# A change to a kernel

A Trainium2 kernel in raw Bass. Each change is traced through the code before it is run; then its result is given, and at the end why.

## The inputs

From the reference program:

~~~python
kernel_name = 'mk_adaln_d1_jaxref_r8_c929d4'
~~~

The reference program's inputs, by name, type and shape:

~~~text
L0_attn_x: float32 [16, 256, 128]
L0_attn_ln1_w: float32 [128]
L0_attn_Wq: float32 [128, 128]
L0_attn_Wk: float32 [128, 128]
L0_attn_Wv: float32 [128, 128]
L0_attn_rel_bias: float32 [32, 16]
L0_attn_scale: float32 [16]
L0_attn_Wo: float32 [128, 128]
L0_attn_ln2_w: float32 [128]
L0_attn_W1: float32 [128, 512]
L0_attn_W2: float32 [512, 128]
L0_ffn_gate_w: float32 [32, 128]
L0_ffn_w1: float32 [32, 128, 96]
L0_ffn_w3: float32 [32, 128, 96]
L0_ffn_w2: float32 [32, 96, 128]
L0_ffn_e_bias: float32 [32]
L0_c: float32 [16, 128]
L0_wmod: float32 [128, 768]
~~~

## The kernel

This version passes the check below. Parts that the changes do not touch are left out, as marked.

~~~python
from contextlib import ExitStack
import numpy as np
import concourse.bass as bass
from concourse import mybir
ALU = mybir.AluOpType
ACT = mybir.ActivationFunctionType
F32 = mybir.dt.float32
BF16 = mybir.dt.bfloat16
I32 = mybir.dt.int32
U32 = mybir.dt.uint32
AX_X = mybir.AxisListType.X
RMAX = bass.bass_isa.ReduceOp.max
P = 128
NB, SEQ, D = 16, 256, 128
TPB = SEQ // P
NT = NB * TPB
H, HD = 16, 8
HID = 512
NBUCKET, MAXDIST = 32, 128
NE, TOPK, INNER = 32, 4, 96
LN_EPS, RMS_EPS, KQ_EPS = 1e-5, 1e-6, 1e-6
MASKED = -1e30
SAFE = 80.0
RL = 3 * P
UNITS = H // 2
HW = SEQ + P
UW = 2 * HW
SLOT = 64
REGION = NB * SEQ + P
DUMMY = NE * REGION
# ... lines 31 to 36 stand in the diff
    out = np.zeros((NBUCKET, RL), np.float32)
    exact = NBUCKET // 2
    for d in range(1, SEQ):
# ... lines 40 to 46 left out
def build(nc, x, ln1_w, Wq, Wk, Wv, rel_bias, scale, Wo, ln2_w, W1, W2, gate_w, w1, w3, w2, e_bias, c, wmod,
          onehot, out):
    ctx = ExitStack()
    with ctx:
        def sb(name, shape, dt=F32):
            return ctx.enter_context(nc.sbuf_tensor(name, shape, dt))
        def sem(name):
# ... lines 54 to 61 left out
        ident = sb("ident", [P, P])
        identb = sb("identb", [P, P], BF16)
        tri = sb("tri", [P, P], BF16)
        onesb = sb("onesb", [P, P], BF16)
# ... lines 66 to 70 left out
        w1s = sb("w1s", [P, HID])
        w2s = sb("w2s", [P, HID // P, D])
# ... lines 73 to 75 left out
        gateT = sb("gateT", [P, NE])
# ... lines 77 to 87 left out
        modb = sb("modb", [P, NB, 4, D])
        X = sb("X", [P, NT, D])
        Y = sb("Y", [P, NT, D])
# ... lines 91 to 93 left out
        stats = sb("stats", [P, NT, 6])
        mean = sb("mean", [P, NT])
        var = sb("var", [P, NT])
        rstd = sb("rstd", [P, NT])
        st1 = sb("st1", [P, NT])
        st2 = sb("st2", [P, NT])
        XH = sb("XH", [P, TPB, D])
# ... lines 101 to 109 left out
        NARG = 2 * TPB * H + TPB
        arg = sb("arg", [P, NARG])
        rs = sb("rs", [P, NARG])
        nt1 = sb("nt1", [P, NARG])
        nt2 = sb("nt2", [P, NARG])
        em = sb("em", [P, TPB])
        L = [sb(f"L{i}", [P, UW]) for i in range(2)]
        LM = sb("LM", [P, UW])
        PR = [sb(f"PR{i}", [P, UW]) for i in range(4)]
        YT = sb("YT", [P, H // 4, SEQ])
        rden = sb("rden", [P, TPB, H])
        YN = sb("YN", [P, TPB, D])
        YNT = sb("YNT", [P, SEQ])
        mT = [YT[:, 2 * i, :] for i in range(2)]
        YS = [YT[:, 2 * i + 1, :].rearrange("p (t d) -> p t d", t=TPB) for i in range(2)]
        hid = [sb(f"hid{i}", [P, HID // P, SEQ]) for i in range(2)]
        zt = XH
        hid_flat = [hid[i][:, :, :].rearrange("p c t -> p (c t)") for i in range(2)]
        mrow = hid_flat[1][0:NB, 0:4 * D].rearrange("b (m d) -> b m d", m=4)
# ... lines 129 to 136 stand in the diff
        top = sb("top", [P, TPB, 8])
        topi = sb("topi", [P, TPB, 8], U32)
        OH = sb("OH", [P, TPB, TOPK, NE])
        OHT = sb("OHT", [P, TPB, TOPK, NE])
        maskb = sb("maskb", [P, TPB, NE], BF16)
        seen = sb("seen", [P, NE], BF16)
# ... lines 143 to 149 stand in the diff
        cnt = sb("cnt", [P, NE])
        cnti = sb("cnti", [P, NE], I32)
        ntile = sb("ntile", [P, NE])
# ... lines 153 to 156 left out
        ge2 = sb("ge2", [P, 2, NE])
        tv = sb("tv", [P, 4])
        treg = sb("treg", [1, 4, P], I32)
# ... lines 160 to 166 stand in the diff
        aa = [QKN[:, 0:XG * INNER], QKR[:, 0:XG * INNER]]
        aT = [hid[1][:, 0:2, :].rearrange("p a b -> p (a b)"), YT[:, 2:4, :].rearrange("p a b -> p (a b)")]
        yo = [hid[1][:, 2:4, :].rearrange("p a b -> p (a b)"), YT[:, 0:2, :].rearrange("p a b -> p (a b)")]
        gidx = [sb(f"gidx{i}", [P, TOPK], I32) for i in range(2)]
        G = [SLOTS[:, i, :, :].rearrange("p a b -> p (a b)").bitcast(F32)[:, 0:TOPK * D]
             .rearrange("p (k d) -> p k d", k=TOPK) for i in range(2)]
        acc = [sb(f"acc{i}", [P, D]) for i in range(2)]
        PS = ctx.enter_context(nc.psum_tensor("PS", [P, 8, 512], F32))
        names = """ld_c ld_x ld_w ld_b ld_e pool_c pool_s pool_n credit
            sc_act sc_dve sc_pe md_pe md_dve wr_mod ld_mod gt_pe gt_dve dr_pe dr_dve wr_dist rep_dist ld_bias bias0
            dve_s ln_ready flag_ready x_stats
            xh_ready xt_done hT_ready qkv_done sq_done ss_ready rs_done v_ready qn_done parts slots_ready qkt_done
# ... lines 179 to 185 stand in the diff
        s = {n: sem(n) for n in names}
        block = ctx.enter_context(nc.Block())
        def bank(b, n=512, m=0):
            return PS[:, b, m:m + n]
        def settle(eng):
            eng.sem_inc(s["settled"], 1)
        class Steps:
            def __init__(self, eng, name, start=0, alone=False):
                self.eng, self.sem, self.n, self.at, self.alone = eng, s[name], start, 0, alone
            def __call__(self, ins):
                ins.then_inc(self.sem, 1)
                self.n += 1
                return ins
            def wait(self):
                self.eng.wait_ge(self.sem, self.at + self.n)
                if self.alone:
                    settle(self.eng)
        def rsqrt(eng, step, y, a, t1, t2, fused=True):
            step(eng.tensor_scalar(y.bitcast(I32), a.bitcast(I32), -0.5, float(0x5f3759df), ALU.mult, ALU.add))
            for _ in range(3):
                step.wait()
                step(eng.tensor_tensor(t1, y, y, ALU.mult))
                step.wait()
                if fused:
                    step(eng.scalar_tensor_tensor(t2, t1, -0.5, a, ALU.mult, ALU.mult))
                    step.wait()
                    last = step(eng.scalar_tensor_tensor(y, t2, 1.5, y, ALU.add, ALU.mult))
                else:
                    step(eng.tensor_tensor(t2, t1, a, ALU.mult))
                    step.wait()
                    step(eng.tensor_scalar(t1, t2, -0.5, 1.5, ALU.mult, ALU.add))
# ... lines 217 to 240 stand in the diff
            return tok(buf, b, t).rearrange("p a d -> p (a d)")
        @block.sync
        def _(sp):
            for dst, src in ((csb[:, :], c), ):
                sp.dma_start(dst, src).then_inc(s["ld_c"], 16)
            sp.dma_start(modb[:, 0:2, :, :].rearrange("p a b d -> p (a b d)")[:, 0:6 * D], wmod).then_inc(s["ld_c"], 16)
            sp.dma_start(relb[:, :], rel_bias).then_inc(s["ld_b"], 16)
            sp.dma_start(oneh[:, :], onehot).then_inc(s["ld_b"], 16)
            sp.dma_start(scol[:, :], scale.rearrange("(h a) -> h a", a=1)).then_inc(s["ld_b"], 16)
            sp.dma_start(srow[:, :], scale.rearrange("(a h) -> a h", a=1).to_broadcast([P, H])).then_inc(s["ld_b"], 16)
            xv = x.rearrange("b (t p) d -> p (b t) d", p=P)
            for i in range(4):
                sp.dma_start(X[:, i * 8:(i + 1) * 8, :], xv[:, i * 8:(i + 1) * 8, :]).then_inc(s["ld_x"], 16)
            for dst, src in ((wqkv[:, 0:D], Wq), (wqkv[:, D:2 * D], Wk), (wqkv[:, 2 * D:], Wv), (wo[:, :], Wo),
                             (w1s[:, :], W1), (w2s[:, :, :], W2.rearrange("(c p) d -> p c d", p=P)),
                             (ln1[:, :], ln1_w.rearrange("(p a) -> p a", a=1)),
                             (ln2[:, :], ln2_w.rearrange("(p a) -> p a", a=1)), (gate[:, :], gate_w),
                             (ebias[:, :], e_bias.rearrange("(a e) -> a e", a=1).to_broadcast([P, NE])),
                             (w2e[:, :, :], w2.rearrange("e i d -> i e d"))):
                sp.dma_start(dst, src).then_inc(s["ld_w"], 16)
# ... lines 261 to 263 left out
            sp.dma_start(dist_rep, dist_row.rearrange("h (a l) -> h a l", a=1).to_broadcast([H, P, RL])).then_inc(s["rep_dist"], 16)
            sp.wait_ge(s["rep_dist"], 16)
            for h in range(H):
                for n, w in ((0, SEQ), (1, P)):
                    src = bass.AP(dist_rep.tensor, h * P * RL + P - 1, [[RL - 1, P], [1, w]])
                    at = (h % 2) * HW + (SEQ if n else 0)
                    sp.dma_start(BIAS[:, h // 2, at:at + w], src).then_inc(s["ld_bias"], 16)
# ... lines 271 to 281 left out
            sp.dma_start(xs[DUMMY:DUMMY + P, :], zeros).then_inc(s["zero_done"], 16)
            sp.wait_ge(s["rows_ready"], 1)
            with sp.Fori(0, NE) as e:
                row = sp.value_load(rowi[0:1, bass.ds(e, 1)], min_val=0, max_val=DUMMY - P)
                sp.dma_start(xs[bass.ds(row, P), :], zeros).then_inc(s["zero_done"], 16)
            sp.wait_ge(s["zero_done"], 16 * (NE + 1))
            sp.wait_ge(s["scat0"], 16 * NT * TOPK // 2)
            sp.wait_ge(s["scat1"], 16 * NT * TOPK // 2)
            sp.wait_ge(s["t_ready"], 1)
            rows_of = treg[0:1, 2:4, :].rearrange("p a b -> p (a b)")
            def load_pair(i, buf):
                rows = load_many(mybir.EngineType.SP, rows_of, i * XG, DUMMY)
                for j in range(2 * XG):
                    sp.dma_start(xg[buf + j // XG][:, (j % XG) * P:(j % XG + 1) * P],
                                 xs[bass.ds(rows[j], P), :]).then_inc(s[f"x_rows{buf + j // XG}"], 16)
# ... lines 297 to 312 left out
            for par in range(2):
                sp.wait_ge(s[f"ost{par}"], 16 + 16 * NT // 2)
        @block.gpsimd
        def _(pool):
# ... lines 317 to 342 left out
            pool.sem_inc(s["hr_ready"], 2)
# ... lines 344 to 368 left out
            def row_max(b, units):
                with pool.If(big == 1):
                    for u in units:
                        pool.wait_ge(s["g_in"], b * UNITS + u + 1)
                        settle(pool)
                        pool.partition_all_reduce(LM[:, :], L[u % 2][:, :], P, RMAX).then_inc(s["g_max"], 1)
# ... lines 375 to 383 left out
            sequence(0, 0)
            with pool.Fori(0, (NB - 2) // 2) as two:
                b = two * 2 + 1
# ... lines 387 to 403 stand in the diff
                    pool.wait_ge(s["y_ev"], i + par + 1 + 2)
                    settle(pool)
                    pool.dma_start(ys[bass.ds((i + par) * XG * P, XG * P), :].rearrange("(j p) d -> p j d", p=P),
                                   yo[par].rearrange("p (j d) -> p j d", j=XG)).then_inc(s["yst"], 16)
                    pool.wait_ge(s["yst"], 16 * (i + par) + 16)
                    pool.sem_inc(s["y_free"], 1)
            pool.wait_ge(s["pos_all"], 1)
            with pool.Fori(0, NT // 2) as two:
                n = two * 2
                for par in range(2):
                    pool.wait_ge(s["g_free"], n + par + 1)
                    settle(pool)
                    pool.tensor_copy(gidx[par][:, :], POS[:, bass.ds((n + par) * TOPK, TOPK)]).then_inc(s["pool_g"], 1)
                    pool.wait_ge(s["pool_g"], n + par + 1)
                    settle(pool)
                    for k in range(TOPK):
                        pool.indirect_dma_start(out=G[par][:, k, :], out_offset=None, in_=ys,
                                                in_offset=bass.IndirectOffsetOnAxis(ap=gidx[par][:, k:k + 1], axis=0)
                                                ).then_inc(s[f"gsem{par}"], 16)
        @block.scalar
        def _(act):
            act.sem_inc(s["qkt_act"], 2)
            act.sem_inc(s["exp_done"], 2)
            act.sem_inc(s["ynt_ready"], 1)
            act.sem_inc(s["y_ready"], 1)
            act.wait_ge(s["ld_c"], 32)
            act.activation(cth[:, :], csb[:, :], ACT.Tanh, scale=0.5).then_inc(s["sc_act"], 1)
            def make_hT(b, par):
# ... lines 432 to 435 left out
                act.activation(hsq[:, :], bank(CTX, SEQ, SEQ), ACT.Square, bias=c0, scale=a).then_inc(s["hT_ready"], 1)
# ... lines 437 to 448 left out
            def qk_half(b, par, qk):
                act.wait_ge(s["qkt_done"], b * 4 + 2 * qk + 1)
                act.activation(QKT[par][:, qk, :, 0:P], bank(PRE).bitcast(BF16).rearrange("p (u t) -> p u t", u=UNITS),
                               ACT.Copy).then_inc(s["qkt_act"], 1)
            def exp(b, u):
# ... lines 454 to 456 left out
                act.activation(PR[u % 4][:, :], L[u % 2][:, :], ACT.Exp).then_inc(s["exp_done"], 1)
            def context(b, half):
                act.wait_ge(s["pv_done"], b * 4 + 2 * half + 2 + 2)
                act.activation(YT[:, 2 * half:2 * half + 2, :].rearrange("p g t -> p (g t)"), bank(CTX + half),
                               ACT.Copy).then_inc(s["yt_ready"], 1)
            def yn_T(b):
                act.wait_ge(s["o4_done"], b + 1)
                act.activation(YNT[:, :], bank(CTX, SEQ), ACT.Copy).then_inc(s["ynt_ready"], 1)
            def y_out(b):
                act.wait_ge(s["o5_done"], b + 1 + 2)
                act.activation(tok(Y, b, 0, TPB), bank(CTX + 1, SEQ).rearrange("p (t d) -> p t d", t=TPB),
                               ACT.Copy).then_inc(s["y_ready"], 1)
# ... lines 469 to 501 left out
            sequence(0, 0, first=True)
            with act.Fori(0, (NB - 4) // 2) as two:
                b = two * 2 + 1
                sequence(b, 1)
                sequence(b + 1, 0)
            sequence(NB - 3, 1)
            sequence(NB - 2, 0, last_two=True)
# ... lines 509 to 531 stand in the diff
                act.activation(sg[par].rearrange("p (a b i) -> p a b i", a=2, b=2),
                               PS[:, 2 + 2 * par:4 + 2 * par, 0:4 * INNER]
                               .rearrange("p a (b g i) -> p a b g i", b=2, g=2)[:, :, :, 0, :],
                               ACT.Silu).then_inc(s["sg_act"], 1)
            def a_T(i, par):
                act.wait_ge(s["at_pe"], i + 1)
                act.wait_ge(s["y_pe"], i + 1)
                act.activation(aT[par][0:INNER, :], PS[0:INNER, 2 + 2 * par, :], ACT.Copy).then_inc(s["at_act"], 1)
            act.sem_inc(s["at_act"], 2)
            with act.Fori(0, XSTEPS // 2) as two:
                i = two * 2
# ... lines 543 to 547 left out
        def _(pe):
            pe.sem_inc(s["pv_done"], 2)
            pe.sem_inc(s["o5_done"], 2)
            pe.sem_inc(s["xt_done"], 1)
            pe.wait_ge(s["pool_c"], 1)
            pe.wait_ge(s["sc_dve"], 1)
            pe.transpose(bank(0, NB), cth[:, :], ident[0:NB, 0:NB]).then_inc(s["sc_pe"], 1)
# ... lines 555 to 558 left out
            pe.matmul(PS[0:NB, 2, :], scT[:, :], wm[:, 2 * D:6 * D], start=True, stop=True).then_inc(s["md_pe"], 1)
# ... lines 560 to 562 left out
            pe.transpose(bank(4, NE), gate[:, :], ident[0:NE, 0:NE]).then_inc(s["gt_pe"], 1)
# ... lines 564 to 592 left out
            def scores(b, par, u):
# ... lines 594 to 597 left out
                at = S_A if u % 2 == 0 else S_B
# ... lines 599 to 669 left out
            x_T(0, first=True)
# ... lines 671 to 675 left out
            sequence(0, 0, first=True)
            with pe.Fori(0, (NB - 4) // 2) as two:
                b = two * 2 + 1
# ... lines 679 to 681 left out
            sequence(NB - 2, 0, last_two=True)
            sequence(NB - 1, 1, last=True, last_two=True)
            ctx_T(NB - 1)
# ... lines 685 to 731 stand in the diff
            for j in range(4):
                last = pe.matmul(PS[0:1, 1, j * P:(j + 1) * P], tv[:, j:j + 1], ident[:, :], start=True, stop=True)
            last.then_inc(s["tv_pe"], 1)
# ... lines 735 to 738 left out
            def rows_T(i, buf, turn):
                pe.wait_ge(s[f"x_rows{buf}"], 16 * XG * (turn + 1))
                pe.wait_ge(s["xt_ev"], i + 1)
                for j in range(XG):
                    last = pe.transpose(bank(buf % 2, P, j * P), xg[buf][:, j * P:(j + 1) * P], ident[:, :])
                last.then_inc(s["xt_pe"], 1)
            def gate_up(i, par, experts):
# ... lines 746 to 748 left out
                settle(pe)
# ... lines 750 to 760 left out
            def down(i, par, experts):
# ... lines 762 to 764 left out
                for j, e in enumerate(experts):
                    last = pe.matmul(bank(6 + par, P, j * P), aT[par][0:INNER, j * P:(j + 1) * P], w2f[:, bass.ds(e * D, D)],
                                     start=True, stop=True)
                last.then_inc(s["y_pe"], 1)
            pe.sem_inc(s["y_pe"], 2)
            rows_T(0, 0, 0)
            rows_T(1, 1, 0)
            with pe.Fori(0, XSTEPS // 4) as four:
# ... lines 773 to 781 left out
                        down(i + par, par, ex[par * XG:(par + 1) * XG])
        @block.vector
        def _(dve):
# ... lines 785 to 791 stand in the diff
            dve.sem_inc(s["y_free"], 2)
            dve.sem_inc(s["g_free"], 2)
            for n in range(2):
                dve.sem_inc(s[f"ost{n}"], 16)
# ... lines 796 to 830 left out
            dve.tensor_copy(gateT[:, :], bank(4, NE)).then_inc(s["gt_dve"], 1)
# ... lines 832 to 851 left out
            dve.sem_inc(s["x_stats"], 1)
# ... lines 853 to 881 left out
            def split(b):
# ... lines 883 to 890 left out
                dve.tensor_tensor(qr[0], qn[0], slot(0, 0)[:, :, 0, :], ALU.subtract).then_inc(s["parts"], 1)
                dve.wait_ge(s["parts"], b * 6 + 2)
                dve.tensor_tensor(qr[1], qn[1], slot(1, 1)[:, :, 0, :], ALU.subtract).then_inc(s["parts"], 1)
# ... lines 894 to 907 left out
            def add(b, u):
# ... lines 909 to 911 left out
                at = S_A if u % 2 == 0 else S_B
# ... lines 913 to 915 left out
                with dve.If(big == 1):
# ... lines 917 to 920 left out
                    dve.tensor_tensor(m[:, :, P:SEQ], m[:, :, P:SEQ], m[:, :, SEQ:], ALU.max).then_inc(s["g_dve"], 1)
                    dve.wait_ge(s["g_dve"], b * UNITS + u + 1)
                    dve.tensor_tensor(v[:, :, 0:SEQ], v[:, :, 0:SEQ], m[:, :, 0:SEQ], ALU.subtract)
                    dve.tensor_tensor(v[:, :, SEQ:], v[:, :, SEQ:], m[:, :, P:SEQ], ALU.subtract).then_inc(s["l_ready"], 1)
                with dve.Else():
                    plus_bias().then_inc(s["l_ready"], 1)
            def normalize(b):
# ... lines 928 to 931 left out
                dve.tensor_tensor(YN[:, :, :].rearrange("p t (h d) -> p t h d", d=HD), v[:, :, :, 0:HD],
                                  rden[:, :, :].unsqueeze(3).to_broadcast([P, TPB, H, HD]), ALU.mult).then_inc(s["o3_done"], 1)
# ... lines 934 to 960 left out
            sequence(0, 0, first=True)
            with dve.Fori(0, (NB - 4) // 2) as two:
                b = two * 2 + 1
# ... lines 964 to 970 left out
            row_stats(dve, st, Y)
            mean_var(dve, st)
            st.wait()
            st(dve.tensor_tensor(st1[:, :], mean[:, :], mean[:, :], ALU.mult))
            st.wait()
            st(dve.scalar_tensor_tensor(var[:, :], st1[:, :], RMS_EPS, var[:, :], ALU.add, ALU.add))
            st.wait()
# ... lines 978 to 1032 stand in the diff
                step(dve.tensor_tensor(sel[:, :, :], score[:, :, :], ebias[:, :].unsqueeze(1).to_broadcast([P, TPB, NE]), ALU.add))
                step.wait()
                settle(dve)
# ... lines 1036 to 1038 left out
                step.wait()
                settle(dve)
                for t in range(TPB):
# ... lines 1042 to 1052 stand in the diff
                dve.tensor_reduce(maskb[:, :, :], OH[:, :, :, :].rearrange("p t k e -> p t e k"), AX_X, ALU.max
                                  ).then_inc(s["r_mask"], 1)
                dve.tensor_scalar(IDX[:, bass.ds(b * TPB * TOPK, TPB * TOPK)], ids, 0.0, None, ALU.add)
                step(dve.tensor_tensor(OHT[:, :, :, :], OH[:, :, :, :],
                                       score[:, :, :].unsqueeze(2).to_broadcast([P, TPB, TOPK, NE]), ALU.mult))
                step.wait()
                step(dve.tensor_reduce(rk[:, :], oht, AX_X, ALU.add))
                step.wait()
                step(dve.tensor_reduce(wsum[:, :], rk[:, :].rearrange("p (t k) -> p t k", t=TPB), AX_X, ALU.add))
                step.wait()
                step(dve.reciprocal(wsum[:, :], wsum[:, :]))
                step.wait()
# ... lines 1065 to 1089 stand in the diff
            dve.scalar_tensor_tensor(rowi[:, :], iota_e[0:1, :], float(REGION), cnt[0:1, :], ALU.mult, ALU.add
                                     ).then_inc(s["rows_ready"], 1)
            st(dve.tensor_scalar(cnti[:, :], cnt[:, :], float(P - 1), None, ALU.add))
# ... lines 1093 to 1099 left out
            st(dve.tensor_tensor(tstart[:, :], tend[:, :], ntile[:, :], ALU.subtract))
# ... lines 1101 to 1104 left out
            st(dve.tensor_tensor(ge2[:, :, :], ge[:, :, :], ntile[:, :].unsqueeze(1).to_broadcast([P, 2, NE]), ALU.mult))
            st(dve.tensor_reduce(tv[:, 0:2], ge[:, :, :], AX_X, ALU.add))
# ... lines 1107 to 1116 left out
            dve.tensor_scalar(tv[:, 0:2], tv[:, 0:2], float(NE - 1), None, ALU.min).then_inc(s["tv_ready"], 1)
# ... lines 1118 to 1155 left out
            with dve.Fori(0, NT // 2) as two:
                n2 = two * 2
                for par in range(2):
                    n = n2 + par
                    dve.wait_ge(s[f"gsem{par}"], n2 * (TOPK * 8) + 16 * TOPK)
# ... lines 1161 to 1168 left out
                    dve.sem_inc(s["g_free"], 1)
# ... lines 1170 to 1196 left out
~~~

## The check

Each version is built for the chip and then run in the instruction-level simulator with its race detector on. The run must end, and the outputs must be finite and agree with the reference within bounds. A version can fail by a data race, a semaphore race, a deadlock, NaN or inf, wrong values, a read of memory that it has not written, or a refusal by the build. The simulator fills memory that was never written with NaN and refuses most reads of bytes that still belong to an earlier tile.

## Change 1, to the kernel above

~~~diff
--- before.py
+++ after.py
@@ -31,6 +31,7 @@
 XTILES = NT * TOPK + NE
 XG = 4
 XSTEPS = XTILES // XG
+GROUP = 4
 S_A, S_B = 0, 2
 PRE, CTX = 4, 6
 def bucket_one_hot():
@@ -129,8 +130,8 @@
         mtmp = hid_flat[1][0:NB, 4 * D:6 * D].rearrange("b (m d) -> b m d", m=2)
         oneh = hid_flat[0][0:NBUCKET, 0:RL]
         drow = hid_flat[0][0:H, RL:2 * RL]
-        H2 = [hid[i][:, 0, :].rearrange("p (t d) -> p t d", t=TPB) for i in range(2)]
-        H2T = [hid[i][:, 1, :] for i in range(2)]
+        H2 = [PR[i][:, 0:SEQ].rearrange("p (t d) -> p t d", t=TPB) for i in range(GROUP)]
+        H2T = [PR[i][:, SEQ:2 * SEQ] for i in range(2)]
         th = sb("th", [P, TPB, NE])
         score = sb("score", [P, TPB, NE])
         sel = sb("sel", [P, TPB, NE])
@@ -143,7 +144,11 @@
         rank = sb("rank", [P, TPB, NE])
         rk = sb("rk", [P, TPB * TOPK])
         wsum = sb("wsum", [P, TPB])
-        posi = [sb(f"posi{i}", [P, TPB * TOPK], I32) for i in range(2)]
+        posi = [sb(f"posi{i}", [P, TPB * TOPK], I32) for i in range(GROUP)]
+        mean_g = sb("mean_g", [P, GROUP * TPB])
+        rstd_g = sb("rstd_g", [P, GROUP * TPB])
+        var_g = sb("var_g", [P, GROUP * TPB])
+        tg = [sb(f"tg{i}", [P, GROUP * TPB]) for i in range(3)]
         IDX = sb("IDX", [P, NT * TOPK])
         RK = sb("RK", [P, NT * TOPK])
         WT = sb("WT", [P, NT * TOPK])
@@ -160,7 +165,7 @@
         rowi = sb("rowi", [1, NE], I32)
         POS = sb("POS", [P, NT * TOPK], I32)
         BIG = V[0][:, :, :, :].rearrange("p t h s -> p (t h s)")
-        zeros = hid[0][:, 2, 0:P]
+        zeros = L[0][:, 0:P]
         xg = [PR[i][:, 0:XG * P] for i in range(4)]
         xgT = [V[1][:, i, :, :].rearrange("p h s -> p (h s)") for i in range(2)]
         sg = [L[i][:, 0:XG * INNER] for i in range(2)]
@@ -179,7 +184,7 @@
             qkt_act qkt_dve qk_done l_ready g_max g_in g_dve exp_done pv_done yt_ready o2_done o3_done o4_done
             ynt_ready o5_done y_ready
             c_s ys_staged m_t m_tev m_hid relu_act relu_dve m_z z_done x_done
-            r_s h2_ready r_t r_tev r_lg r_th r_mask r_rank r_evac pos_ready
+            m_s rt_s rg_s h2_free h2_ready r_t r_tev r_lg r_th r_mask r_rank r_evac pos_ready
             d_s cnt_pe zero_ready zero_done x_meta x_rows0 x_rows1 x_rows2 x_rows3 sc_done tv_pe tv_ready rows_ready t_ready w_free
             xt_pe xt_ev gu_pe sg_act a_dve at_pe at_act y_pe y_ev yst y_free pos_all settled hr_ready
             idx_in gsem0 gsem1 acc_s acc_ready g_free ost0 ost1 e_s scat0 scat1 pool_g""".split()
@@ -217,24 +222,23 @@
                     step.wait()
                     last = step(eng.tensor_tensor(y, y, t1, ALU.mult))
             return last
-        def mean_var(dve, step):
+        def mean_var(dve, step, n=NT, mean=mean, var=var, tmp=rstd, st1=st1, st2=st2):
             step.wait()
-            step(dve.tensor_tensor(st1[:, :], stats[:, :, 1], stats[:, :, 4], ALU.add))
-            step(dve.tensor_tensor(st2[:, :], stats[:, :, 1], stats[:, :, 4], ALU.subtract))
-            step(dve.tensor_tensor(rstd[:, :], stats[:, :, 2], stats[:, :, 5], ALU.add))
+            step(dve.tensor_tensor(st1[:, 0:n], stats[:, 0:n, 1], stats[:, 0:n, 4], ALU.add))
+            step(dve.tensor_tensor(st2[:, 0:n], stats[:, 0:n, 1], stats[:, 0:n, 4], ALU.subtract))
+            step(dve.tensor_tensor(tmp[:, 0:n], stats[:, 0:n, 2], stats[:, 0:n, 5], ALU.add))
             step.wait()
-            step(dve.tensor_scalar(mean[:, :], st1[:, :], 0.5, None, ALU.mult))
-            step(dve.scalar_tensor_tensor(st2[:, :], st2[:, :], 0.25, st2[:, :], ALU.mult, ALU.mult))
+            step(dve.tensor_scalar(mean[:, 0:n], st1[:, 0:n], 0.5, None, ALU.mult))
+            step(dve.scalar_tensor_tensor(st2[:, 0:n], st2[:, 0:n], 0.25, st2[:, 0:n], ALU.mult, ALU.mult))
             step.wait()
-            step(dve.scalar_tensor_tensor(var[:, :], rstd[:, :], 1.0 / D, st2[:, :], ALU.mult, ALU.add))
+            step(dve.scalar_tensor_tensor(var[:, 0:n], tmp[:, 0:n], 1.0 / D, st2[:, 0:n], ALU.mult, ALU.add))
         def load_many(engine, table, at, top):
             return nc.values_load_multi_w_load_instructions(table[:, bass.ds(at, 8)], engines=[engine], min_val=0,
                                                             max_val=top)[1]
         def row_stats(dve, step, src):
-            with dve.Fori(0, NT) as n:
-                dve.bn_stats(stats[:, bass.ds(n, 1), :].rearrange("p a s -> p (a s)"),
-                             src[:, bass.ds(n, 1), :].rearrange("p a d -> p (a d)")).then_inc(step.sem, 1)
-            step.n += NT
+            for n in range(NT):
+                last = dve.bn_stats(stats[:, n, :], src[:, n, :])
+            step(last)
         def tok(buf, b, t=0, n=1):
             return buf[:, bass.ds(b * TPB + t, n), :]
         def tok1(buf, b, t):
@@ -387,17 +391,24 @@
                 sequence(b, 1)
                 sequence(b + 1, 0)
             sequence(NB - 1, 1, last=True)
-            with pool.Fori(0, NB // 2) as two:
-                b = two * 2
-                for par in range(2):
-                    pool.wait_ge(s["pos_ready"], b + par + 1)
+            def scatter(g, first=False):
+                for j in range(GROUP):
+                    b = g * GROUP + j
+                    pool.wait_ge(s["pos_ready"], b + 1)
                     settle(pool)
                     for t in range(TPB):
                         for k in range(TOPK):
                             pool.indirect_dma_start(
                                 out=xs, out_offset=bass.IndirectOffsetOnAxis(
-                                    ap=posi[par][:, t * TOPK + k:t * TOPK + k + 1], axis=0),
-                                in_=H2[par][:, t, :], in_offset=None).then_inc(s[f"scat{par}"], 16)
+                                    ap=posi[j][:, t * TOPK + k:t * TOPK + k + 1], axis=0),
+                                in_=H2[j][:, t, :], in_offset=None).then_inc(s[f"scat{j % 2}"], 16)
+                    if not first or j > 0:
+                        pool.wait_ge(s[f"scat{(j + 1) % 2}"], (g * GROUP + j + 1) // 2 * (TPB * TOPK * 16))
+                        pool.sem_inc(s["h2_free"], 1)
+            pool.sem_inc(s["h2_free"], GROUP)
+            scatter(0, first=True)
+            with pool.Fori(1, NB // GROUP) as g:
+                scatter(g)
             with pool.Fori(0, XSTEPS // 2) as two:
                 i = two * 2
                 for par in range(2):
@@ -509,23 +520,27 @@
             sequence(NB - 1, 1, last=True, last_two=True)
             yn_T(NB - 1)
             y_out(NB - 1)
-            with act.Fori(0, NB // 2) as two:
-                b = two * 2
-                for par in range(2):
-                    act.wait_ge(s["m_t"], b + par + 1)
-                    act.activation(mT[par], bank(par, SEQ), ACT.Copy).then_inc(s["m_tev"], 1)
-                for par in range(2):
-                    act.wait_ge(s["m_hid"], b + par + 1)
-                    act.activation(hid[par][:, 0:2, :].rearrange("p c t -> p (c t)"), bank(2 + 2 * par),
-                                   ACT.Relu).then_inc(s["relu_act"], 1)
-            with act.Fori(0, NB // 2) as two:
-                b = two * 2
-                for par in range(2):
-                    act.wait_ge(s["r_t"], b + par + 1)
-                    act.activation(H2T[par], bank(4 * par, SEQ), ACT.Copy).then_inc(s["r_tev"], 1)
-                    act.wait_ge(s["r_lg"], b + par + 1)
-                    act.activation(th[:, :, :].rearrange("p t e -> p (t e)"), bank(4 * par + 1, TPB * NE),
-                                   ACT.Tanh, scale=0.5).then_inc(s["r_th"], 1)
+            def group(g, mlp=True, route=True):
+                for j in range(GROUP):
+                    m, r, par = g * GROUP + j, (g - 1) * GROUP + j, j % 2
+                    if mlp:
+                        act.wait_ge(s["m_t"], m + 1)
+                        act.activation(mT[par], bank(0, SEQ), ACT.Copy).then_inc(s["m_tev"], 1)
+                    if route:
+                        act.wait_ge(s["r_t"], r + 1)
+                        act.activation(H2T[par], bank(4, SEQ), ACT.Copy).then_inc(s["r_tev"], 1)
+                    if mlp:
+                        act.wait_ge(s["m_hid"], m + 1)
+                        act.activation(hid[par][:, 0:2, :].rearrange("p c t -> p (c t)"), bank(1),
+                                       ACT.Relu).then_inc(s["relu_act"], 1)
+                    if route:
+                        act.wait_ge(s["r_lg"], r + 1)
+                        act.activation(th[:, :, :].rearrange("p t e -> p (t e)"), bank(5, TPB * NE),
+                                       ACT.Tanh, scale=0.5).then_inc(s["r_th"], 1)
+            group(0, route=False)
+            with act.Fori(1, NB // GROUP) as g:
+                group(g)
+            group(NB // GROUP, mlp=False)
             def silu(i, par):
                 act.wait_ge(s["gu_pe"], i + 1)
                 act.wait_ge(s["a_dve"], i + 1)
@@ -685,47 +700,51 @@
             yn_T(NB - 1)
             y_out(NB - 1, 1)
             pe.wait_ge(s["y_ready"], NB + 1)
-            with pe.Fori(0, NB // 2) as two:
-                b = two * 2
-                for par in range(2):
-                    pe.wait_ge(s["ys_staged"], b + par + 1)
-                    for t in range(TPB):
-                        last = pe.transpose(bank(par, P, t * P), YS[par][:, t, :], ident[:, :])
-                    last.then_inc(s["m_t"], 1)
-                for par in range(2):
-                    pe.wait_ge(s["m_tev"], b + par + 1)
-                    for ch in range(HID // P):
-                        last = pe.matmul(bank(2 + 2 * par + ch // 2, SEQ, (ch % 2) * SEQ), w1s[:, ch * P:(ch + 1) * P],
-                                         mT[par], start=True, stop=True)
-                    last.then_inc(s["m_hid"], 1)
-                for par in range(2):
-                    pe.wait_ge(s["relu_act"], b + par + 1)
-                    pe.wait_ge(s["relu_dve"], b + par + 1)
-                    pe.wait_ge(s["z_done"], b + par + 1)
-                    for t in range(TPB):
+            def group(g, mlp=True, route=True):
+                for j in range(GROUP):
+                    m, r, par = g * GROUP + j, (g - 1) * GROUP + j, j % 2
+                    if mlp:
+                        pe.wait_ge(s["ys_staged"], m + 1)
+                        for t in range(TPB):
+                            last = pe.transpose(bank(0, P, t * P), YS[par][:, t, :], ident[:, :])
+                        last.then_inc(s["m_t"], 1)
+                    if route:
+                        pe.wait_ge(s["h2_ready"], r + 1)
+                        for t in range(TPB):
+                            last = pe.transpose(bank(4, P, t * P), H2[j][:, t, :], ident[:, :])
+                        last.then_inc(s["r_t"], 1)
+                    if mlp:
+                        pe.wait_ge(s["m_tev"], m + 1)
                         for ch in range(HID // P):
-                            last = pe.matmul(bank(6 + par, P, t * P), hid[par][:, ch, t * P:(t + 1) * P], w2s[:, ch, :],
-                                             start=(ch == 0), stop=(ch == HID // P - 1))
-                    last.then_inc(s["m_z"], 1)
-            with pe.Fori(0, NB // 2) as two:
-                b = two * 2
-                for par in range(2):
-                    at = 4 * par
-                    pe.wait_ge(s["h2_ready"], b + par + 1)
-                    for t in range(TPB):
-                        last = pe.transpose(bank(at, P, t * P), H2[par][:, t, :], ident[:, :])
-                    last.then_inc(s["r_t"], 1)
-                    pe.wait_ge(s["r_tev"], b + par + 1)
-                    for t in range(TPB):
-                        last = pe.matmul(bank(at + 1, NE, t * NE), H2T[par][:, t * P:(t + 1) * P], gateT[:, :],
-                                         start=True, stop=True)
-                    last.then_inc(s["r_lg"], 1)
-                    pe.wait_ge(s["r_mask"], b + par + 1)
-                    pe.matmul(bank(at + 2, NE), tri[:, :], maskb[:, 0, :], start=True, stop=False)
-                    pe.matmul(bank(at + 2, NE), onesb[:, :], seen[:, :], start=False, stop=True)
-                    pe.matmul(bank(at + 2, NE, NE), tri[:, :], maskb[:, 1, :], start=True, stop=False)
-                    pe.matmul(bank(at + 2, NE, NE), onesb[:, :], maskb[:, 0, :], start=False, stop=False)
-                    pe.matmul(bank(at + 2, NE, NE), onesb[:, :], seen[:, :], start=False, stop=True).then_inc(s["r_rank"], 1)
+                            last = pe.matmul(bank(1 + ch // 2, SEQ, (ch % 2) * SEQ), w1s[:, ch * P:(ch + 1) * P],
+                                             mT[par], start=True, stop=True)
+                        last.then_inc(s["m_hid"], 1)
+                    if route:
+                        pe.wait_ge(s["r_tev"], r + 1)
+                        for t in range(TPB):
+                            last = pe.matmul(bank(5, NE, t * NE), H2T[par][:, t * P:(t + 1) * P], gateT[:, :],
+                                             start=True, stop=True)
+                        last.then_inc(s["r_lg"], 1)
+                    if mlp:
+                        pe.wait_ge(s["relu_act"], m + 1)
+                        pe.wait_ge(s["relu_dve"], m + 1)
+                        pe.wait_ge(s["z_done"], m + 1)
+                        for t in range(TPB):
+                            for ch in range(HID // P):
+                                last = pe.matmul(bank(3, P, t * P), hid[par][:, ch, t * P:(t + 1) * P], w2s[:, ch, :],
+                                                 start=(ch == 0), stop=(ch == HID // P - 1))
+                        last.then_inc(s["m_z"], 1)
+                    if route:
+                        pe.wait_ge(s["r_mask"], r + 1)
+                        pe.matmul(bank(6, NE), tri[:, :], maskb[:, 0, :], start=True, stop=False)
+                        pe.matmul(bank(6, NE), onesb[:, :], seen[:, :], start=False, stop=True)
+                        pe.matmul(bank(6, NE, NE), tri[:, :], maskb[:, 1, :], start=True, stop=False)
+                        pe.matmul(bank(6, NE, NE), onesb[:, :], maskb[:, 0, :], start=False, stop=False)
+                        pe.matmul(bank(6, NE, NE), onesb[:, :], seen[:, :], start=False, stop=True).then_inc(s["r_rank"], 1)
+            group(0, route=False)
+            with pe.Fori(1, NB // GROUP) as g:
+                group(g)
+            group(NB // GROUP, mlp=False)
             pe.wait_ge(s["pos_ready"], NB)
             pe.matmul(bank(0, NE), onesb[:, :], seen[:, :], start=True, stop=True).then_inc(s["cnt_pe"], 1)
             pe.wait_ge(s["tv_ready"], 1)
@@ -785,7 +804,7 @@
             st = Steps(dve, "dve_s")
             dve.sem_inc(s["qkt_dve"], 2)
             dve.sem_inc(s["l_ready"], 2)
-            dve.sem_inc(s["z_done"], 2)
+            dve.sem_inc(s["z_done"], 1)
             dve.sem_inc(s["xt_ev"], 2)
             dve.sem_inc(s["a_dve"], 2)
             dve.sem_inc(s["y_ev"], 2)
@@ -978,55 +997,62 @@
             rsqrt(dve, st, rstd[:, :], var[:, :], st1[:, :], st2[:, :])
             st.wait()
             dve.wait_ge(s["ld_mod"], 16)
-            base_m = st.n
-            with dve.Fori(0, NB // 2) as two:
-                b = two * 2
-                step = Steps(dve, "dve_s")
-                step.at = b * 2 + base_m
-                for par in range(2):
-                    dve.tensor_scalar(YS[par], tok(Y, b + par, 0, TPB), 0.0, None, ALU.add).then_inc(s["ys_staged"], 1)
-                for par in range(2):
-                    dve.wait_ge(s["m_hid"], b + par + 1)
-                    dve.tensor_scalar(hid[par][:, 2:4, :].rearrange("p c t -> p (c t)"), bank(3 + 2 * par), 0.0, None,
-                                      ALU.max).then_inc(s["relu_dve"], 1)
-                for par in range(2):
-                    dve.wait_ge(s["m_z"], b + par + 1)
-                    for t in range(TPB):
-                        last = dve.scalar_tensor_tensor(zt[:, t, :], bank(6 + par, P, t * P),
-                                                        rstd[:, bass.ds((b + par) * TPB + t, 1)], YS[par][:, t, :],
-                                                        ALU.mult, ALU.add)
-                    last.then_inc(s["z_done"], 1)
-                    dve.wait_ge(s["z_done"], b + par + 1 + 2)
-                    step(dve.tensor_tensor(zt[:, :, :], zt[:, :, :], modb[:, bass.ds(b + par, 1), 0, :].to_broadcast([P, TPB, D]),
-                                           ALU.mult))
-                    step.wait()
-                    step(dve.tensor_tensor(tok(X, b + par, 0, TPB), tok(X, b + par, 0, TPB), zt[:, :, :], ALU.add))
-                    step.wait()
-            st.n = base_m + 2 * NB
             dve.memset(zeros, 0.0).then_inc(s["zero_ready"], 1)
-            row_stats(dve, st, X)
-            mean_var(dve, st)
-            st.wait()
-            st(dve.tensor_scalar(var[:, :], var[:, :], LN_EPS, None, ALU.add))
-            st.wait()
-            rsqrt(dve, st, rstd[:, :], var[:, :], st1[:, :], st2[:, :])
-            st.wait()
-            base_r = st.n
-            STEPS_R = 12
-            def route(b, par, before=None):
-                step = Steps(dve, "dve_s")
-                step.at = b * STEPS_R + base_r
-                if before is not None:
-                    dve.wait_ge(s[f"scat{par}"], before * (TPB * TOPK * 16))
-                for t in range(TPB):
-                    last = dve.tensor_scalar(H2[par][:, t, :], tok1(X, b, t), mean[:, bass.ds(b * TPB + t, 1)],
-                                             rstd[:, bass.ds(b * TPB + t, 1)], ALU.subtract, ALU.mult)
+            STEPS_M, STEPS_R, STEPS_G = 4, 15, 16
+            def stage(b, par):
+                dve.tensor_scalar(YS[par], tok(Y, b, 0, TPB), 0.0, None, ALU.add).then_inc(s["ys_staged"], 1)
+            def relu(b, par):
+                dve.wait_ge(s["m_hid"], b + 1)
+                dve.tensor_scalar(hid[par][:, 2:4, :].rearrange("p c t -> p (c t)"), bank(2), 0.0, None,
+                                  ALU.max).then_inc(s["relu_dve"], 1)
+            def mlp_out(b, j):
+                step = Steps(dve, "m_s")
+                step.at = b * STEPS_M
+                dve.wait_ge(s["m_z"], b + 1)
+                for t in range(TPB):
+                    last = dve.scalar_tensor_tensor(zt[:, t, :], bank(3, P, t * P), rstd[:, bass.ds(b * TPB + t, 1)],
+                                                    YS[j % 2][:, t, :], ALU.mult, ALU.add)
+                last.then_inc(s["z_done"], 1)
+                dve.wait_ge(s["z_done"], b + 1 + 1)
+                step(dve.tensor_tensor(zt[:, :, :], zt[:, :, :], modb[:, bass.ds(b, 1), 0, :].to_broadcast([P, TPB, D]),
+                                       ALU.mult))
+                step.wait()
+                step(dve.tensor_tensor(tok(X, b, 0, TPB), tok(X, b, 0, TPB), zt[:, :, :], ALU.add))
+                step.wait()
+                settle(dve)
+                for t in range(TPB):
+                    step(dve.bn_stats(stats[:, j * TPB + t, :], tok1(X, b, t)))
+                step.wait()
+                assert step.n == STEPS_M, step.n
+            def group_stats(g):
+                step = Steps(dve, "rg_s")
+                step.at = g * STEPS_G
+                mean_var(dve, step, GROUP * TPB, mean_g, var_g, tg[0], tg[1], tg[2])
+                step.wait()
+                step(dve.tensor_scalar(var_g[:, :], var_g[:, :], LN_EPS, None, ALU.add))
+                step.wait()
+                rsqrt(dve, step, rstd_g[:, :], var_g[:, :], tg[1][:, :], tg[2][:, :])
+                step.wait()
+                assert step.n == STEPS_G + 1, step.n
+            def modulated(b, j):
+                step = Steps(dve, "rt_s")
+                step.at = b * STEPS_R
+                dve.wait_ge(s["h2_free"], b + 1)
+                for t in range(TPB):
+                    c_ = j * TPB + t
+                    last = dve.tensor_scalar(H2[j][:, t, :], tok1(X, b, t), mean_g[:, c_:c_ + 1], rstd_g[:, c_:c_ + 1],
+                                             ALU.subtract, ALU.mult)
                 step(last)
                 step.wait()
-                step(dve.tensor_tensor(H2[par], H2[par], modb[:, bass.ds(b, 1), 2, :].to_broadcast([P, TPB, D]), ALU.mult))
-                step.wait()
-                dve.tensor_tensor(H2[par], H2[par], modb[:, bass.ds(b, 1), 1, :].to_broadcast([P, TPB, D]),
+                step(dve.tensor_tensor(H2[j], H2[j], modb[:, bass.ds(b, 1), 2, :].to_broadcast([P, TPB, D]), ALU.mult))
+                step.wait()
+                dve.tensor_tensor(H2[j], H2[j], modb[:, bass.ds(b, 1), 1, :].to_broadcast([P, TPB, D]),
                                   ALU.add).then_inc(s["h2_ready"], 1)
+            ids = nt1[:, 0:TPB * TOPK]
+            oht = OHT[:, :, :, :].rearrange("p t k e -> p (t k) e")
+            def pick(b):
+                step = Steps(dve, "rt_s", start=2)
+                step.at = b * STEPS_R
                 dve.wait_ge(s["r_th"], b + 1)
                 step(dve.tensor_scalar(score[:, :, :], th[:, :, :], 0.5, 0.5, ALU.mult, ALU.add))
                 step.wait()
@@ -1042,11 +1068,9 @@
                     last = dve.max_index(topi[:, t, :], top[:, t, :], sel[:, t, :])
                 step(last)
                 step.wait()
-                ids = nt1[:, 0:TPB * TOPK]
                 step(dve.tensor_copy(ids.rearrange("p (t k) -> p t k", t=TPB), topi[:, :, 0:TOPK]))
                 step.wait()
                 oh = OH[:, :, :, :].rearrange("p t k e -> p (t k) e")
-                oht = OHT[:, :, :, :].rearrange("p t k e -> p (t k) e")
                 step(dve.tensor_tensor(oh, iota_e[:, :].unsqueeze(1).to_broadcast([P, TPB * TOPK, NE]),
                                        ids.unsqueeze(2).to_broadcast([P, TPB * TOPK, NE]), ALU.is_equal))
                 step.wait()
@@ -1065,25 +1089,44 @@
                 dve.tensor_tensor(WT[:, bass.ds(b * TPB * TOPK, TPB * TOPK)].rearrange("p (t k) -> p t k", t=TPB),
                                   rk[:, :].rearrange("p (t k) -> p t k", t=TPB),
                                   wsum[:, :].unsqueeze(2).to_broadcast([P, TPB, TOPK]), ALU.mult)
+                assert step.n == STEPS_R - 3, step.n
+            def place(b, j):
+                step = Steps(dve, "rt_s", start=STEPS_R - 3)
+                step.at = b * STEPS_R
                 dve.wait_ge(s["r_rank"], b + 1)
-                dve.tensor_tensor(OHT[:, :, :, :], OH[:, :, :, :],
-                                  bank(4 * par + 2, TPB * NE).rearrange("p (t e) -> p t e", t=TPB).unsqueeze(2)
-                                  .to_broadcast([P, TPB, TOPK, NE]), ALU.mult).then_inc(s["r_s"], 1)
-                dve.tensor_tensor(seen[:, :], seen[:, :], maskb[:, 0, :], ALU.add).then_inc(s["r_s"], 1)
-                dve.wait_ge(s["r_s"], b * 3 + 2)
+                step(dve.tensor_tensor(OHT[:, :, :, :], OH[:, :, :, :],
+                                       bank(6, TPB * NE).rearrange("p (t e) -> p t e", t=TPB).unsqueeze(2)
+                                       .to_broadcast([P, TPB, TOPK, NE]), ALU.mult))
+                step(dve.tensor_tensor(seen[:, :], seen[:, :], maskb[:, 0, :], ALU.add))
+                step.wait()
                 dve.tensor_tensor(seen[:, :], seen[:, :], maskb[:, 1, :], ALU.add)
-                dve.tensor_reduce(rk[:, :], oht, AX_X, ALU.add).then_inc(s["r_s"], 1)
-                dve.wait_ge(s["r_s"], b * 3 + 3)
+                step(dve.tensor_reduce(rk[:, :], oht, AX_X, ALU.add))
+                step.wait()
                 dve.tensor_scalar(RK[:, bass.ds(b * TPB * TOPK, TPB * TOPK)], rk[:, :], 0.0, None, ALU.add)
-                dve.scalar_tensor_tensor(posi[par][:, :], ids, float(REGION), rk[:, :], ALU.mult, ALU.add
+                dve.scalar_tensor_tensor(posi[j][:, :], ids, float(REGION), rk[:, :], ALU.mult, ALU.add
                                          ).then_inc(s["pos_ready"], 1)
                 assert step.n == STEPS_R, step.n
-            for par in range(2):
-                route(par, par)
-            with dve.Fori(1, NB // 2) as two:
-                for par in range(2):
-                    route(two * 2 + par, par, before=two)
-            st.n = base_r + NB * STEPS_R
+            def group(g, mlp=True, route=True):
+                for j in range(GROUP):
+                    m, r = g * GROUP + j, (g - 1) * GROUP + j
+                    if mlp:
+                        stage(m, j % 2)
+                    if route:
+                        modulated(r, j)
+                    if mlp:
+                        relu(m, j % 2)
+                    if route:
+                        pick(r)
+                    if mlp:
+                        mlp_out(m, j)
+                    if route:
+                        place(r, j)
+                if mlp:
+                    group_stats(g)
+            group(0, route=False)
+            with dve.Fori(1, NB // GROUP) as g:
+                group(g)
+            group(NB // GROUP, mlp=False)
             dve.wait_ge(s["cnt_pe"], 1)
             st(dve.tensor_copy(cnt[:, :], bank(0, NE)))
             st.wait()
~~~

### Trace

**Step 1, the hunks in order.**
- `GROUP = 4` is added.
- `H2` becomes four views `PR[i][:, 0:256]`. `H2T` becomes `PR[0..1][:, 256:512]`.
- `posi` grows to four. `mean_g`, `rstd_g`, `var_g` and `tg[0..2]`, each [P, 8], are new.
- `zeros` moves from `hid[0]` to `L[0][:, 0:P]`.
- Semaphore `r_s` goes; `m_s rt_s rg_s h2_free` come.
- `mean_var` takes a width and buffers. `row_stats` is unrolled with one increment.
- Pool: `scatter(g)` runs over groups and increments `h2_free`.
- ACT and PE: `group(g)` interleaves MLP batch m with routing batch r = m - 4, on banks 0-3 and 4-6.
- Vector: `z_done` is seeded with 1, not 2. The two loops become `stage`, `modulated`, `relu`, `pick`, `mlp_out`, `place` and `group_stats`.

**Step 2, the views.** PR is [P, 768] wide, so columns 0:256 and 256:512 fit and are disjoint. `xg` later covers `PR[i][:, 0:512]`. Are H2 and H2T finished by then? Sync waits `scat0` and `scat1` at 16·32·4/2 = 1024 each. Per parity there are 8 batches × 8 DMAs × 16 = 1024, so every scatter has landed, and each scatter follows `pos_ready`, which follows the PE reads of its batch. `zeros` in `L[0]` is memset after the attention phase. The expert `sg` in `L[0]` is written only after `gu_pe`, which needs `x_rows`, which is issued after sync's `zero_done` wait. These bytes are ordered.

**Step 3, `row_stats`.** Thirty-two `bn_stats` run and only the last goes through `step(last)`. The following `step.wait()` waits for that one; the page on PSUM in the Trainium skill gives VectorE a strict FIFO queue, so the last completing covers the earlier ones. `stats[:, n, :]` is [P, 6], as the old rearranged slice was.

**Step 4, pool and `h2_free`.** The seed is 4. In `scatter(0, first=True)`, j=0 releases nothing. At j=1 the wait is `scat0` ≥ (0+1+1)//2·128 = 128, when only batch 0 has used `scat0`, so all of it is home, and `h2_free` becomes 5. At j=2, `scat1` ≥ 128 gives 6; at j=3, `scat0` ≥ 256 gives 7. In g=1, j=0, `scat1` ≥ (4+0+1)//2·128 = 256, which is batches 1 and 3, gives 8. `modulated(4)` needs 5, and batch 0 is free by then. `modulated(7)` needs 8, which comes once batch 4 has been placed, and `place(4)` precedes `modulated(7)` on Vector. The chain advances. Whether `//` on a loop value is accepted is not visible in the printed lines.

**Step 5, deadlock in the interleave, g=1, j=0 (m=4, r=0).**
- Vector: stage, modulated, relu (`m_hid`), pick (`r_th`), mlp_out (`m_z`), place (`r_rank`).
- PE: `m_t`, `r_t`, `m_hid`, `r_lg`, `m_z`, `r_rank`.
- ACT: `m_tev`, `r_tev`, `relu_act`, `r_th`.

Each wait is met by an earlier item on the partner engine. `z_done` starts at 1, PE needs m+1, and `mlp_out` waits for b+2 after its own increment. These values agree.

**Step 6, banks.** Bank 0 is rewritten at m+1; PE has by then waited `m_tev` for m. Banks 1 and 2 are rewritten after `relu_act` and `relu_dve`. Bank 3 waits on `z_done`. Bank 4 waits on `r_tev`. Bank 5 is rewritten after the `r_mask` wait of the batch before, which follows `r_th`. Bank 6 is rewritten after `r_mask` of r, and Vector issues that after later waits in `pick(r)` that cover its `place(r-1)` read. No bank conflict appears.

**Step 7, the counters of `Steps`.** Each stage sets `step.at` to trip × constant, so the constant must equal the increments per trip.
- `m_s`: one multiply, one add and two `bn_stats` make 4 = `STEPS_M`.
- `rt_s`: `modulated` makes 2. `pick` makes score, sel, max, max_index, ids, oh, product, rk, wsum and reciprocal, 10 in all, giving 12 = `STEPS_R - 3`. (The max is in omitted lines; the assert fixes the total.) `place` makes 3, giving 15.
- `rg_s`: `mean_var` makes 3 + 2 + 1 = 6. The `LN_EPS` add makes 7. `rsqrt` makes 1 + 3·3 = 10, all fused. The total is 17.

The assert reads `step.n == STEPS_G + 1`, with `STEPS_G` = 16, so the build accepts 17. The base, however, is `step.at = g * STEPS_G`, that is 16·g. Does anything put the missing one back? `Steps(dve, "rg_s")` starts with n = 0, no seed or decrement of `rg_s` is printed, and every `step(...)` performs `then_inc(self.sem, 1)`. The base lags by g.

**Step 8, `group_stats` by hand.**
- g=0: the semaphore starts at 0 with base 0. Every wait is exact, and it ends at 17.
- g=1: the semaphore starts at 17 with base 16. The opening wait, for 16, passes; `stats` is already covered by `m_s`. The three first operations bring 18 (`tg[1]`, st1), 19 (`tg[2]`, st2) and 20 (`tg[0]`, tmp). The next wait is for 16+3 = 19, so st1 and st2 are covered but tmp is not. Then `mean` brings 21 and the in-place `0.25 * st2 * st2` brings 22. The next wait is for 16+5 = 21: it covers `mean` but not the squaring of st2. The following instruction, `var = tmp/D + st2`, reads `tg[2]` while its write is not waited for.
- After that each wait in the chain lets exactly the latest producer go uncovered: the epsilon add reads `var_g`, `rsqrt` reads y, t1 and t2, each one instruction after its write. At g=2 the base lags by two and at g=3 by three.
- The closing `step.wait()` waits for 16+17 = 33 while the last update of `rstd_g` brings 34, so `modulated` may also start on an unfinished `rstd_g`.

**Step 9, can same-engine order rescue this?** The vector engine page of the Trainium skill states that the drain between operations does not make a same-engine read-after-write safe, and that a semaphore or an intervening operation removes the stale read. Here producer and consumer are adjacent, with the wait already met by an earlier increment. FIFO issue therefore does not order the write of `tg[2]` before the read.

**Step 10, which class.** All `rg_s` increments come from Vector in one order and the waiter is Vector itself, so the threshold is reached by a definite increment, only the wrong one. The fault is thus an unordered access to SBUF, not an ambiguous wait. Stale statistics could also yield wrong values, but the race detector meets the unordered pair first, in g=1, the first trip of the loop.

**Step 11, weighing.** Views, scatter credits, banks and the other counters hold. The lag of `rg_s` is certain on every run from g=1 on, and the first uncovered pair is the squaring of `tg[2]` and the `var_g` instruction. The forecast is a data race reported in `group_stats`.

Verdict before the run: it fails with a data race (chance of passing: 5 in 100).

### Result

The version failed with a data race.

~~~text
RaceCondition: Single-core race (core 0)
READ(tg2) without proper synchronization with prior op WRITE(tg2) which is DVE instruction #730, but this READ is only synchronized with DVE instructions through #729.
Prior Instruction I-5978 : DVE TensorScalarPtr out=[dt.float32@tg2_set:[[8, 128], [1, 8]]] in=[dt.float32@tg2_set:[[8, 128], [1, 8]], 0.25, dt.float32@tg2_set:[[8, 128], [1, 8]]] op0=AluOpType.mult reverse0=False op1=AluOpType.mult reverse1=False apply_transpose=False is_tensor_scalar_addr=False is_scalar_tensor_tensor=True is_tensor_tensor_scan=False negate_second_output=False  update:S[rg_s]++1
Current Instruction I-5982 : DVE TensorScalarPtr wait:S[rg_s]>=R[DVE_tmp_5979] out=[dt.float32@var_g_set:[[8, 128], [1, 8]]] in=[dt.float32@tg0_set:[[8, 128], [1, 8]], 0.0078125, dt.float32@tg2_set:[[8, 128], [1, 8]]] op0=AluOpType.mult reverse0=False op1=AluOpType.add reverse1=False apply_transpose=False is_tensor_scalar_addr=False is_scalar_tensor_tensor=True is_tensor_tensor_scan=False negate_second_output=False  update:S[rg_s]++1
~~~

## Trying a fix

Steps 7 and 8 found it: DVE #730 is the `tg2` squaring, the 22nd `rg_s` increment at g=1, while the read's wait asks only for 21, hence #729. `STEPS_G` must be 17, and the assert must demand it; `STEPS_M` and `STEPS_R` already match their counts.

~~~diff
--- before.py
+++ after.py
@@ -999,5 +999,5 @@
             dve.wait_ge(s["ld_mod"], 16)
             dve.memset(zeros, 0.0).then_inc(s["zero_ready"], 1)
-            STEPS_M, STEPS_R, STEPS_G = 4, 15, 16
+            STEPS_M, STEPS_R, STEPS_G = 4, 15, 17
             def stage(b, par):
                 dve.tensor_scalar(YS[par], tok(Y, b, 0, TPB), 0.0, None, ALU.add).then_inc(s["ys_staged"], 1)
@@ -1034,5 +1034,5 @@
                 rsqrt(dve, step, rstd_g[:, :], var_g[:, :], tg[1][:, :], tg[2][:, :])
                 step.wait()
-                assert step.n == STEPS_G + 1, step.n
+                assert step.n == STEPS_G, step.n
             def modulated(b, j):
                 step = Steps(dve, "rt_s")
~~~

With base 17·g, the wait before the `var_g` instruction at g=1 asks for 17+5 = 22 and covers the squaring; every later wait, the closing one included, is exact. No threshold exceeds the increments already issued, so no deadlock arises, and no space is added. The remaining risk is a second fault in the group loop or the expert phase that the early stop hid; the scatter credits, shared views and banks were recounted and agree. Chance of passing: 88 in 100.

The patched version passed the check.

The run confirms the constant 17 and the assert, which the build would refuse if only one of them changed. It also shows that the early stop hid no second fault in the simulated run; the patched version was not run on a chip. The patch cures the fault, since each wait in `group_stats` now counts its own trip's producers. It gives up no part of the interleave, and the other printed bases need no mending.

## Why change 1 failed

The rule comes from the code: for a wait to count this trip's own producers exactly, `step.at` must equal all the increments made on the same semaphore before the trip, any made before the loop included.

Before the change, `mean_var`, the `LN_EPS` add and `rsqrt` ran on `X` once for all batches before routing, outside any loop, on `st`, whose `st.n` counted each of their increments, so this chain had no per-trip base that could lag.

A chip would likely be harmed (not run): the reader directly follows the writer, and the drain alone does not make that safe.

The trace in hindsight. Steps 7 and 8 decided it: one counted a trip's increments against the base, the other ran the second trip and found the first uncovered pair.

Step 2 rests on left-out lines where it ties `gu_pe` to `x_rows`; the wait of `silu` on `gu_pe` is printed. Step 7 takes the maximum from left-out lines, with the printed assert fixing that total.

The patched version differs from the failing one only in the `rg_s` constant and its assert. So step 4's doubt about `//` on a loop value is settled for the build, and the scatter credits, banks and other counters pass the simulator unchanged. The trace named no second fault.

To carry over. When a looped block waits on a semaphore with a base of trip × constant, count the increments that one trip makes on that semaphore and compare them with the constant, then run the second trip, since a first trip with base 0 hides a wrong constant. Here the assert at the end of the whole chain compared against the constant plus one, which gave the mismatch away.
